# Two conditioned transformer blocks with attention and MLP over 16 sequences

A Trainium2 kernel in raw Bass, and a series of changes to it. Each change is traced through the code, then its result is given.

The kernel runs a single-head block and then a 16-head block over `B` = 16 sequences of 128 tokens, writing one instruction stream per engine and ordering them with named semaphores. In the second attention TensorE, ScalarE and VectorE each have their own `step(b)`, and GpSimd and SyncE their own loop over `b`: the tensor engine computes scores, transposed scores, weighted values, back transposes and the projection, ScalarE does the exponentials and PSUM copies, VectorE the maxima, normalisation and statistics, and GpSimd the residuals. The eight banks of `ps` are shared by many of these products, so every tensor write must wait for the ScalarE or VectorE read that went before it in the same bank. Small SBUF tiles such as `onT`, `on` and `attn` alternate between two buffers. SyncE spreads queries and keys and inserts the transposed row maxima by DMA.

## The inputs

The reference program's inputs, by name, type and shape:

~~~text
x: float32 [16, 128, 128]
cond_1024: float32 [16, 128]
mask_BxS_bk1: bool [16, 128]
L0_cond_norm1_w: float32 [128]
L0_cond_film1_w: float32 [128, 256]
L0_cond_film1_b: float32 [256]
L0_cond_q_w: float32 [128, 128]
L0_cond_q_b: float32 [128]
L0_cond_k_w: float32 [128, 128]
L0_cond_k_b: float32 [128]
L0_cond_v_w: float32 [128, 128]
L0_cond_v_b: float32 [128]
L0_cond_proj_w: float32 [128, 128]
L0_cond_proj_b: float32 [128]
L0_cond_norm2_w: float32 [128]
L0_cond_film2_w: float32 [128, 256]
L0_cond_film2_b: float32 [256]
L0_cond_mlp_w1: float32 [128, 512]
L0_cond_mlp_b1: float32 [512]
L0_cond_mlp_w2: float32 [512, 128]
L0_cond_mlp_b2: float32 [128]
L1_cond_qkv_w: float32 [384, 128]
L1_cond_qkv_b: float32 [384]
L1_cond_proj_w: float32 [128, 128]
L1_cond_proj_b: float32 [128]
L1_cond_fc1_w: float32 [512, 128]
L1_cond_fc1_b: float32 [512]
L1_cond_fc2_w: float32 [128, 512]
L1_cond_fc2_b: float32 [128]
L1_cond_ada_w: float32 [768, 128]
L1_cond_ada_b: float32 [768]
~~~

## The kernel

This version passes the check below. Parts that the changes do not touch are left out, as marked.

~~~python
from contextlib import ExitStack
import concourse.bass as bass
from concourse import mybir
F32 = mybir.dt.float32
F32R = mybir.dt.float32r
BF16 = mybir.dt.bfloat16
I32 = mybir.dt.int32
ALU = mybir.AluOpType
ACT = mybir.ActivationFunctionType
AX = mybir.AxisListType
B, N, C = 16, 128, 128
H, HD = 16, 8
F = 4 * C
FC = F // C
G = 4
EPS = 1e-6
MASKED = -1e9
MASK_ROW, MAX_ROW = HD, HD + 1
TILE = 32
LEAD = 7
_W = [("cond", B), ("film1", 2 * C), ("film2", 2 * C), ("cols0", 16), ("q", C), ("k", C), ("vt", C),
      ("proj", C), ("x_end", 0), ("mlp1", F), ("mlp2", F), ("m_end", 0), ("ada", 6 * C),
# ... lines 23 to 27 left out
W_ALL = _n
_R = [("proj_b", C), ("mlp_b2", C), ("proj1_b", C), ("fc2_b", C), ("gate_b", 2 * C)]
# ... lines 30 to 33 left out
R_ALL = _n
def build(nc, x, weights, rows, mask, gates, out):
    with ExitStack() as ctx:
        def sb(name, shape, dt=F32):
            return ctx.enter_context(nc.sbuf_tensor(name, shape, dt))
        def sem(name):
            return ctx.enter_context(nc.semaphore(name))
        W = sb("W", [128, W_ALL])
        R = sb("R", [128, R_ALL])
# ... lines 43 to 52 left out
        half = sb("half", [N, B])
        ident = sb("ident", [128, 128])
        xn = [sb(f"xn{u}", [N, G, C]) for u in range(2)]
        hT = [sb(f"hT{u}", [C, G, N]) for u in range(2)]
# ... lines 57 to 82 left out
        aug_rows = nc.dram_tensor("aug_rows", (3, B, N), F32, kind="Internal").ap()
# ... lines 84 to 94 left out
        rden = [sb(f"rden{u}", [N, 16]) for u in range(2)]
        on = [sb(f"on{u}", [N, 16, HD]) for u in range(2)]
        onT = [sb(f"onT{u}", [C, N]) for u in range(2)]
        attn = [sb(f"attn{u}", [N, C]) for u in range(2)]
        gated = [sb(f"gated{u}", [N, C]) for u in range(2)]
        ps = ctx.enter_context(nc.psum_tensor("ps", [128, 8, 512], F32))
        def bank(i):
            return ps[:, i, :].rearrange("p (g n) -> p g n", g=G)
        def w(name, size=C, at=0):
            a = W_AT[name] + at
            return W[:, a:a + size]
        def row(name, size=C, at=0):
            a = R_AT[name] + at
            return R[:, a:a + size]
        def col(name, j):
            return w(name, 1, j)
        COL = {"q_b": 0, "k_b": 1, "v_b": 2, "n1": 3, "n2": 4, "film1": 5, "film2": 7, "mlp_b1": 9}
        COL1 = {"ada": 0, "v_b": 6, "fc1": 7, "q_b": 11, "k_b": 12}
        names = """x_in0 x_in1 x_in2 x_in3 w_film w_attn0 w_ada w_mlp0 w_block1 rows_in mask_in mask_rin gate_out gate_in y_out
# ... lines 114 to 117 left out
            c_pow c_xb c_gp c_xc c_Tx c_h c_Q c_K c_V c_q c_k c_v c_qs c_ks
            c_S c_max c_NT c_nm c_nms0 c_nms1 c_T c_exp c_PV c_oT c_T2 c_rden c_on c_T3 c_onT c_pr c_at c_ga c_res c_st
            d_pow d_xn d_xb d_T d_h d_M1 d_gelu d_M2 d_gm d_gp d_res""".split()
        s = {n: sem(n) for n in names}
        PER_GROUP = 2 * G + 2
        def stats_end(k, g):
            return PER_GROUP * (G * k + g + 1)
        UP = (2, 3, 0, 1)
        K_BANK = (7, 6, 6, 6)
        V_BANK = (4, 6, 6, 6)
        block = ctx.enter_context(nc.Block())
        @block.sync
        def _(sp):
            sp.dma_start(xs[:, 0:G], x[:, 0:G]).then_inc(s["x_in0"], 16)
            for n, (a, b) in enumerate((("q", "x_end"), ("ada", "q1"), ("mlp1", "m_end"), ("q1", None))):
                a, b = W_AT[a], W_AT[b] if b else W_ALL
                sp.dma_start(W[:, a:b], weights[:, a:b]).then_inc(s[("w_attn0", "w_ada", "w_mlp0", "w_block1")[n]], 16)
                if n == 0:
# ... lines 136 to 150 left out
            def spread(to, of, g, signal):
                for r in range(4):
                    sp.dma_start(to[TILE * r:TILE * r + HD, :, G * g:G * g + G], of[TILE * r:TILE * r + TILE])\
                        .then_inc(s[signal], 16)
            def spread_q(g):
                sp.wait_ge(s["c_q"], g + 1)
                spread(q_pad, q_sb, g, "c_qs")
            def spread_k(g):
                sp.wait_ge(s["c_k"], g + 1)
                spread(k_pad, k_sb, g, "c_ks")
            def shift(b):
                sp.wait_ge(s["c_nm"], b + 1)
                sp.dma_start(q_pad[MAX_ROW:128:TILE, :, b], nmT[b % 2][:]).then_inc(s["c_nms" + "01"[b % 2]], 16)
            spread_q(0)
            spread_k(0)
            for b in range(B):
                shift(b)
                if b + G < B and b % G == 0:
                    spread_q(b // G + 1)
                if b + G < B and b % G == 1:
                    spread_k(b // G + 1)
            for n, (b, size) in enumerate(((0, G), (G, G), (2 * G, G), (3 * G, 2), (3 * G + 2, 2))):
                sp.wait_ge(s["d_res"], n + 1)
                sp.dma_start(out[:, b:b + size], xs[:, b:b + size]).then_inc(s["y_out"], 16)
            sp.wait_ge(s["y_out"], 5 * 16)
        @block.tensor
        def _(pe):
            mm = nc.tensor.matmul
            def transposes(dst, src, signal):
                for j in range(G):
                    ins = nc.tensor.transpose(dst[:, j], src[:, j], ident[:])
                ins.then_inc(signal, 1)
            def a_norm(g):
                pe.wait_ge(s["a_xn"], g + 1)
                transposes(bank(0), xn[g % 2], s["a_T"])
            def a_qk(g, n):
                if n == 0:
                    pe.wait_ge(s["a_h"], g + 1)
                mm(ps[:, 1 + n, :], w("qk"[n]), hT[g % 2][:], start=True, stop=True).then_inc(s[("a_Q", "a_K")[n]], 1)
            def a_value(g):
                pe.wait_ge(s["wvp_ok"], 1)
                for j in range(G):
                    ins = mm(bank(3)[:, j], hT[g % 2][:, j], wvp[:], start=True, stop=True, skip_group_check=True)
                ins.then_inc(s["a_V"], 1)
            def a_scores(g):
                u = g % 2
                pe.wait_ge(s["a_qT"], g + 1)
                pe.wait_ge(s["a_kT"], g + 1)
                for j in range(G):
                    ins = mm(bank(4 + 3 * u)[:, j], qT[u][:, j], kT[u][:, j], start=True, stop=True, skip_group_check=True)
                ins.then_inc(s["a_S"], 1)
                pe.wait_ge(s["a_v"], g + 1)
            def a_turn(g):
                pe.wait_ge(s["a_exp"], G * (g + 1))
                transposes(bank(5), p0[g % 2], s["a_PT"])
            def a_weighted(g):
                pe.wait_ge(s["a_pT"], g + 1)
                if g:
                    pe.wait_ge(s["a_res"], G * g)
                for j in range(G):
                    ins = mm(bank(6)[:, j], pT0[g % 2][:, j], v0[g % 2][:, j], start=True, stop=True, skip_group_check=True)
                ins.then_inc(s["a_PV"], 1)
            def m_norm(p, g, t_bank):
                pe.wait_ge(s[p + "xn"], g + 1)
                if g:
                    pe.wait_ge(s[p + "h"], g)
                transposes(bank(t_bank), xn[g % 2], s[p + "T"])
            def m_up(p, g, w1, h_bank, chunks=range(FC), some=slice(None)):
                for f in chunks[some]:
                    if f == chunks[0]:
                        pe.wait_ge(s[p + "h"], g + 1)
                    if g:
                        pe.wait_ge(s[p + "gelu"], FC * (g - 1) + chunks.index(f) + 1)
                    mm(ps[:, h_bank + f, :], w(w1, C, C * f), hT[g % 2][:], start=True, stop=True).then_inc(s[p + "M1"], 1)
            def m_down(p, g, w2, o_bank, js=range(G)):
                pe.wait_ge(s[p + "gelu"], FC * (g + 1))
                if p == "b_" and g:
                    pe.wait_ge(s["b_res"], g)
                if p == "d_" and g > 1:
                    pe.wait_ge(s["d_gm"], g - 1)
                for j in js:
                    for f in range(FC):
                        ins = mm(bank(o_bank)[:, j], hid[g % 2][:, f, j], w(w2, C, C * f),
                                 start=(f == 0), stop=(f == FC - 1), skip_group_check=True)
                    if j == G - 1 or (p == "d_" and j == G // 2 - 1):
                        ins.then_inc(s[p + "M2"], 1)
            def turn_x(b):
                pe.wait_ge(s["c_xc"], b + 1)
                nc.tensor.transpose(ps[:, 6, N * (b % G):N * (b % G) + N], xc[b % 4][:], ident[:]).then_inc(s["c_Tx"], 1)
            def project_q(g):
                pe.wait_ge(s["c_h"], G * (g + 1))
                mm(ps[:, 6, :], w("q1"), hc[g % 2][:], start=True, stop=True).then_inc(s["c_Q"], 1)
            def project_k(g):
                mm(ps[:, K_BANK[g], :], w("k1"), hc[g % 2][:], start=True, stop=True).then_inc(s["c_K"], 1)
            def project_v(g):
                for j in range(G):
                    ins = mm(bank(V_BANK[g])[:, j], hc[g % 2][:, j], w("v1"), start=True, stop=True,
                             skip_group_check=True)
                ins.then_inc(s["c_V"], 1)
            def scores(b):
                if b % G == 0:
                    pe.wait_ge(s["c_qs"], 64 * (b // G + 1))
                    pe.wait_ge(s["c_ks"], 64 * (b // G + 1))
                if b:
                    pe.wait_ge(s["c_max"], 2 * b)
                if b > 1:
                    pe.wait_ge(s["c_exp"], 2 * (b - 2) + 1)
                for t in range(4):
                    for r in range(4):
                        some = slice(TILE * r, TILE * r + TILE)
                        ins = mm(bank(r)[:, t], q_pad[some, t, b], k_pad[some, t, b], start=True, stop=True,
                                 skip_group_check=True)
                ins.then_inc(s["c_S"], 1)
            def scores_t(b):
                pe.wait_ge(s["c_nms" + "01"[b % 2]], 16 * (b // 2 + 1))
                if b + 1 < B:
                    pe.wait_ge(s["c_max"], 2 * (b + 1) + 1)
                else:
                    pe.wait_ge(s["c_exp"], 2 * (b - 1) + 1)
                if b == 0:
                    pe.wait_ge(s["b_res"], 4)
                    pe.wait_ge(s["c_v"], 1)
                else:
                    pe.wait_ge(s["c_oT"], b)
                if b > 1:
                    pe.wait_ge(s["c_onT"], b - 1)
                for t in range(4):
                    for r in range(4):
                        some = slice(TILE * r, TILE * r + TILE)
                        ins = mm(bank((0, 1, 4, 5)[r])[:, t], k_pad[some, t, b], q_pad[some, t, b], start=True, stop=True,
                                 skip_group_check=True)
                ins.then_inc(s["c_T"], 1)
            def turn_maxima(b):
                pe.wait_ge(s["c_max"], 2 * b + 2)
                nc.tensor.transpose(ps[0:16, 7, 3 * N:4 * N], nm[b % 2][:], ident[:]).then_inc(s["c_NT"], 1)
            def weighted(b):
                pe.wait_ge(s["c_exp"], 2 * b + 2)
                pe.wait_ge(s["c_v"], b // G + 1)
                v = vx[b // G % 2][:, b % G].rearrange("n (e j s c) -> n e j s c", e=2, j=4, s=2)
                p = pT[b % 2].rearrange("n (e s) j q -> n e j s q", e=2)
                for e in range(2):
                    for s2 in range(2):
                        for j in range(4):
                            ins = mm(ps[32 * j:32 * j + 32, 5, N * e:N * e + N], v[:, e, j, s2], p[:, e, j, s2],
                                     start=(s2 == 0), stop=(s2 == 1), skip_group_check=True)
                ins.then_inc(s["c_PV"], 1)
            def back_a(b):
                pe.wait_ge(s["c_oT"], b + 1)
                if b:
                    pe.wait_ge(s["c_at"], b)
                for e in range(2):
                    ins = nc.tensor.transpose(ps[:, 7, 128 * e:128 * e + 128], oT[b % 2][:, e], ident[:])
                ins.then_inc(s["c_T2"], 1)
            def back_b(b):
                pe.wait_ge(s["c_on"], b + 1)
                pe.wait_ge(s["c_exp"], min(2 * (b + 1) + 2, 2 * B))
                nc.tensor.transpose(ps[:, 4, 0:N], on[b % 2][:].rearrange("n h d -> n (h d)"), ident[:]).then_inc(s["c_T3"], 1)
            def back_c(b):
                pe.wait_ge(s["c_onT"], b + 1)
                pe.wait_ge(s["c_nm"], min(b + 3, B))
                pe.wait_ge(s["c_on"], min(b + 1, B))
                mm(ps[:, 7, 3 * N:3 * N + C], onT[b % 2][:], w("proj1"), start=True, stop=True).then_inc(s["c_pr"], 1)
            def step(b):
                if b < B:
                    scores(b)
                if 0 <= b - 3 < B:
                    back_b(b - 3)
                if 0 <= b - 2 < B:
                    weighted(b - 2)
                if b and b + LEAD < B:
                    if b % G == 1:
                        pe.wait_ge(s["c_q"], b // G + 2)
                    elif b % G == 2:
                        pe.wait_ge(s["c_k"], b // G + 2)
                    elif b % G == 3:
                        pe.wait_ge(s["c_v"], b // G + 2)
                    turn_x(b + LEAD)
                if 0 <= b - 3 < B:
                    back_c(b - 3)
                if b == B:
                    m_up("d_", 0, "fc1", 0, UP, slice(0, 2))
                if 0 <= b - 1 < B:
                    scores_t(b - 1)
                if 0 <= b - 2 < B:
                    back_a(b - 2)
                if b < B:
                    turn_maxima(b)
                if b % G < 3 and b // G + 1 < B // G:
                    g = b // G + 1
                    pe.wait_ge(s["c_h"], min(b + LEAD + 1, B))
                    if b % G == 0:
                        project_q(g)
                    elif b % G == 1:
                        pe.wait_ge(s["c_q"], g + 1)
                        project_k(g)
                    else:
                        pe.wait_ge(s["c_k"], g + 1)
                        project_v(g)
            pe.wait_ge(s["w_film"], 16)
            for j in range(4):
                ins = mm(ps[:, 7, B * j:B * j + B], w(("film1", "film2")[j // 2], C, C * (j % 2)), w("cond", B),
                         start=(j == 0), stop=True, skip_group_check=True)
            ins.then_inc(s["film_mm"], 1)
            pe.wait_ge(s["ident_ok"], 2)
            a_norm(0)
            pe.wait_ge(s["w_attn0"], 16)
            mm(ps[:, 6, 0:C], w("vt"), w("proj"), start=True, stop=True).then_inc(s["wvp_mm"], 1)
            pe.wait_ge(s["bcol_ok"], 1)
            mm(ps[:, 5, 0:C], bcol[:], w("proj"), start=True, stop=True).then_inc(s["wvp_mm"], 1)
            a_qk(0, 0)
            a_norm(1)
            a_qk(0, 1)
            a_value(0)
            a_scores(0)
            for g in range(3):
                a_qk(g + 1, 0)
                a_qk(g + 1, 1)
# ... lines 368 to 422 left out
            m_norm("d_", 1, 6)
            pe.wait_ge(s["c_exp"], 2 * B - 1)
            m_up("d_", 0, "fc1", 0, UP, slice(2, 4))
            step(B + 1)
# ... lines 427 to 429 left out
            m_norm("d_", 2, 6)
            pe.wait_ge(s["c_at"], B)
            m_down("d_", 0, "fc2", 7)
            m_up("d_", 2, "fc1", 0, UP)
# ... lines 434 to 440 left out
        def _(act):
            a = nc.scalar.activation
            act.dma_start(W[:, 0:W_AT["q"]], weights[:, 0:W_AT["q"]]).then_inc(s["w_film"], 16)
            act.dma_start(R[:, :], rows.partition_broadcast(128)).then_inc(s["rows_in"], 16)
            act.dma_start(mask_i, mask.rearrange("b n -> (b n)").partition_broadcast(128)).then_inc(s["mask_in"], 16)
            act.dma_start(mask_ri[:], mask).then_inc(s["mask_rin"], 16)
            act.wait_ge(s["w_film"], 16)
            a(cond_e[:], w("cond", B), ACT.Exp, scale=-1.0).then_inc(s["silu_e"], 1)
            def affine(p, g, k, src):
                act.wait_ge(s[p + "T"], g + 1)
                for j in range(G):
                    b = G * g + j
                    ins = a(hT[g % 2][:, j], src[:, j], ACT.Identity, bias=shift[:, k, b:b + 1],
                            scale=scale[:, k, b:b + 1])
                ins.then_inc(s[p + "h"], 1)
            def a_kv(g):
                act.wait_ge(s["a_K"], g + 1)
                a(kT[g % 2][:], bank(2), ACT.Identity, bias=col("cols0", COL["k_b"])).then_inc(s["a_kT"], 1)
                act.wait_ge(s["a_V"], g + 1)
                a(v0[g % 2][:], bank(3), ACT.Copy).then_inc(s["a_v"], 1)
            def a_exp(g):
                u = g % 2
                act.wait_ge(s["a_max"], g + 1)
                for j in range(G):
                    a(p0[u][:, j], bank(4 + 3 * u)[:, j], ACT.Exp, bias=amax[:, u, j:j + 1],
                      accum_out=aden[:, u, j:j + 1]).then_inc(s["a_exp"], 1)
            act.wait_ge(s["film_ok"], 2)
            affine("a_", 0, 0, bank(0))
            act.wait_ge(s["wvp_mm"], 1)
            a(wvp[:], ps[:, 6, 0:C], ACT.Copy).then_inc(s["wvp_ok"], 1)
            affine("a_", 1, 0, bank(0))
            a_kv(0)
            a_exp(0)
            for g in range(1, 4):
                a_kv(g)
                if g < 3:
                    affine("a_", g + 1, 0, bank(0))
                else:
                    affine("b_", 0, 1, bank(4))
                a_exp(g)
            def gelus(p, g, func, bcols, bat, h_bank, chunks=range(FC), some=slice(None)):
                for f in chunks[some]:
                    act.wait_ge(s[p + "M1"], FC * g + chunks.index(f) + 1)
                    if g > 1:
                        act.wait_ge(s[p + "M2"], (g - 1) * (2 if p == "d_" else 1))
                    a(hid[g % 2][:, f], bank(h_bank + f), func, bias=col(bcols, bat + f)).then_inc(s[p + "gelu"], 1)
            gelus("b_", 0, ACT.Gelu, "cols0", COL["mlp_b1"], 0)
            affine("b_", 1, 1, bank(4))
            gelus("b_", 1, ACT.Gelu, "cols0", COL["mlp_b1"], 0)
            affine("b_", 2, 1, bank(4))
            gelus("b_", 2, ACT.Gelu, "cols0", COL["mlp_b1"], 0)
            affine("b_", 3, 1, bank(4))
            def front_h(b):
                act.wait_ge(s["c_Tx"], {0: G, G: LEAD + 1}.get(b, b + 1))
                act.wait_ge(s["ada_ok"], 1)
                a(hc[b // G % 2][:, b % G], bank(6)[:, b % G], ACT.Identity, bias=shift[:, 2, b:b + 1],
                  scale=scale[:, 2, b:b + 1]).then_inc(s["c_h"], 1)
            def front_k(g):
                act.wait_ge(s["c_K"], g + 1)
                if g:
                    act.wait_ge(s["c_ks"], 64 * g)
                a(k_sb[:], bank(K_BANK[g]), ACT.Identity, bias=col("cols1", COL1["k_b"])).then_inc(s["c_k"], 1)
            def front_v(g):
                act.wait_ge(s["c_V"], g + 1)
                v = ps[:, V_BANK[g], :].rearrange("n (a k d) -> n a k d", k=2, d=HD)
                slots = vx[g % 2][:].rearrange("n b (a z) -> n (b a) z", z=64)
                for k in range(2):
                    ins = a(slots[:, :, 48 * k:48 * k + HD], v[:, :, k], ACT.Copy)
                ins.then_inc(s["c_v"], 1)
            def weights_of(b, e):
                act.wait_ge(s["c_T"], b + 1)
                a(pT[b % 2][:, 2 * e:2 * e + 2], ps[:, 4 * e:4 * e + 2, :].rearrange("n r (t q) -> n r t q", t=4),
                  ACT.Exp, scale=HD ** -0.5).then_inc(s["c_exp"], 1)
            def turned_o(b):
                act.wait_ge(s["c_T3"], b + 1)
                a(onT[b % 2][:], ps[:, 4, 0:N], ACT.Copy).then_inc(s["c_onT"], 1)
            def back_o(b):
                act.wait_ge(s["c_PV"], b + 1)
                a(oT[b % 2][:], ps[:, 5, 0:2 * N].rearrange("p (e n) -> p e n", e=2), ACT.Copy).then_inc(s["c_oT"], 1)
            def projected(b):
                act.wait_ge(s["c_pr"], b + 1)
                if b > 1:
                    act.wait_ge(s["c_ga"], b - 1)
                a(attn[b % 2][:], ps[:, 7, 3 * N:3 * N + C], ACT.Copy).then_inc(s["c_at"], 1)
            def step(b):
                if 0 <= b - 2 < B - 1:
                    weights_of(b - 2, 1)
                if b % G == 2 and b // G + 1 < B // G:
                    front_k(b // G + 1)
                elif b % G == 3 and b // G + 1 < B // G:
                    front_v(b // G + 1)
                if 0 <= b - 3 < B:
                    turned_o(b - 3)
                if 0 <= b - 2 < B:
                    back_o(b - 2)
                if b and b + LEAD < B:
                    front_h(b + LEAD)
                if 0 <= b - 3 < B:
                    projected(b - 3)
                if 0 <= b - 1 < B:
                    weights_of(b - 1, 0)
            gelu = ACT.Gelu_apprx_tanh
            def d_gelus(g, some=slice(None)):
                gelus("d_", g, gelu, "cols1", COL1["fc1"], 0, UP, some)
            for b in range(G):
                front_h(b)
            front_k(0)
            gelus("b_", 3, ACT.Gelu, "cols0", COL["mlp_b1"], 0)
            act.wait_ge(s["c_vinit"], 2)
            front_v(0)
            for b in range(G, 2 * G):
                front_h(b)
            act.wait_ge(s["spare_ok"], 1)
            a(spare[:], spare[:], ACT.Exp)
            for b in range(B):
                step(b)
            affine("d_", 0, 3, bank(6))
            step(B)
            weights_of(B - 1, 1)
            affine("d_", 1, 3, bank(6))
            d_gelus(0, slice(0, 1))
            step(B + 1)
            d_gelus(0, slice(1, 2))
            step(B + 2)
            d_gelus(0, slice(2, 4))
            d_gelus(1)
            affine("d_", 2, 3, bank(6))
            d_gelus(2)
            affine("d_", 3, 3, bank(6))
            d_gelus(3)
        @block.vector
        def _(dve):
            v = nc.vector
            v.memset(half[:], -0.5).then_inc(s["half_ok"], 1)
            v.memset(spare[:], 0.0).then_inc(s["spare_ok"], 1)
            v.memset(q_pad[:].rearrange("p t b n -> p (t b n)"), 0.0).then_inc(s["pad_zero"], 1)
            def statistics(k, g):
# ... lines 578 to 588 left out
                if k < 2:
                    v.tensor_tensor(mean_sq[:], agg[:, :, 0], agg[:, :, 0], ALU.mult).then_inc(ok, 1)
                    dve.wait_ge(ok, base + 2 * G + 1)
                    v.scalar_tensor_tensor(out=ve, in0=agg[:, :, 1], scalar=EPS, in1=mean_sq[:], op0=ALU.add, op1=ALU.add)\
                        .then_inc(ok, 1)
                else:
                    v.tensor_copy(mean[:, 0, G * g:G * g + G], agg[:, :, 0]).then_inc(ok, 1)
                    v.tensor_scalar(ve, agg[:, :, 1], EPS, None, ALU.add).then_inc(ok, 1)
            def d_norm(g):
                dve.wait_ge(s["d_pow"], g + 1)
                if g > 1:
                    dve.wait_ge(s["d_T"], g - 1)
                for j in range(G):
                    b = G * g + j
                    ins = v.tensor_scalar(xn[g % 2][:, j], xs[:, b], mean[:, 1, b:b + 1], rstd[:, 3, b:b + 1],
                                          ALU.subtract, ALU.mult)
                ins.then_inc(s["d_xn"], 1)
# ... lines 606 to 624 left out
            def a_q(g):
                dve.wait_ge(s["a_Q"], g + 1)
                v.tensor_scalar(qT[g % 2][:], bank(1), col("cols0", COL["q_b"]), C ** -0.5, ALU.add, ALU.mult)\
                    .then_inc(s["a_qT"], 1)
            def a_max(g):
                u = g % 2
                dve.wait_ge(s["a_S"], g + 1)
                v.tensor_reduce(amax[:, u, :], bank(4 + 3 * u), AX.X, ALU.max, negate=True).then_inc(s["a_max"], 1)
            def a_turn(g):
                dve.wait_ge(s["a_PT"], g + 1)
                v.tensor_copy(pT0[g % 2][:], bank(5)).then_inc(s["a_pT"], 1)
            def a_residual(g):
                u = g % 2
                dve.wait_ge(s["a_exp"], G * (g + 1))
                v.reciprocal(arden[:, u, :], aden[:, u, :]).then_inc(s["a_rden"], 1)
                dve.wait_ge(s["a_rden"], g + 1)
                dve.wait_ge(s["a_xb"], g + 1)
                dve.wait_ge(s["a_PV"], g + 1)
                for j in range(G):
                    b = G * g + j
                    v.scalar_tensor_tensor(out=xs[:, b], in0=bank(6)[:, j], scalar=arden[:, u, j:j + 1], in1=xb[:, b],
                                           op0=ALU.mult, op1=ALU.add).then_inc(s["a_res"], 1)
# ... lines 647 to 670 left out
            def b_residual(g):
                b = G * g
                dve.wait_ge(s["b_M2"], g + 1)
                dve.wait_ge(s["b_xb"], g + 1)
                v.tensor_tensor(xs[:, b:b + G], bank(5), xb[:, b:b + G], ALU.add).then_inc(s["b_res"], 1)
                dve.wait_ge(s["b_res"], g + 1)
            def d_residual(g, j, n):
                b = G * g + j
                dve.wait_ge(s["d_M2"], 2 * g + (j + n) // 2)
                rows = slice(j, j + n)
                o = bank(6 if n < G and j else (7, 5)[g % 2])[:, rows]
                v.tensor_tensor(gmul[g % 2][:, rows], o, gate[:, b:b + n, 1, :], ALU.mult).then_inc(s["d_gm"], 1)
                dve.wait_ge(s["d_gm"], g + 1 + j // 2)
                dve.wait_ge(s["d_xb"], g + 1)
                v.tensor_tensor(xs[:, b:b + n], gmul[g % 2][:, rows], xb[:, b:b + n], ALU.add).then_inc(s["d_res"], 1)
            dve.wait_ge(s["ada_mm"], 1)
            for n, j in enumerate((1, 4, 0, 3)):
                dst = scale[:, 2 + n, :] if n < 2 else shift[:, n, :]
                ins = v.tensor_scalar(dst, ps[:, 7, B * n:B * n + B], col("cols1", COL1["ada"] + j),
                                      1.0 if n < 2 else 0.0, ALU.add, ALU.add)
            ins.then_inc(s["ada_ok"], 1)
            v.tensor_tensor(gate_rows[:].rearrange("b g c -> b (g c)"), ps[0:B, 7, C:3 * C], row("gate_b", 2 * C)[0:B, :],
# ... lines 693 to 696 left out
            def front_q(g):
                dve.wait_ge(s["c_Q"], g + 1)
                dve.wait_ge(s["maskb_ok"], 1)
                if g:
                    dve.wait_ge(s["c_qs"], 64 * g)
                v.scalar_tensor_tensor(out=q_sb[:], in0=bank(6), scalar=col("cols1", COL1["q_b"]),
                                       in1=mask_b[:, G * g:G * g + G], op0=ALU.add, op1=ALU.mult).then_inc(s["c_q"], 1)
            def maxima(b):
                dve.wait_ge(s["c_S"], b + 1)
                for e in range(2):
                    v.tensor_reduce(nm[b % 2][:, 8 * e:8 * e + 8],
                                    ps[:, 2 * e:2 * e + 2, :].rearrange("n r (t k) -> n (r t) k", t=4), AX.X, ALU.max,
                                    negate=True).then_inc(s["c_max"], 1)
            def turned_max(b):
                dve.wait_ge(s["c_NT"], b + 1)
                v.tensor_copy(nmT[b % 2][:], ps[0:16, 7, 3 * N:4 * N]).then_inc(s["c_nm"], 1)
            def normalise(b):
                o = ps[:, 7, 0:256].rearrange("n (h z) -> n h z", z=16)
                dve.wait_ge(s["c_T2"], b + 1)
                v.reciprocal(rden[b % 2][:], o[:, :, HD]).then_inc(s["c_rden"], 1)
                dve.wait_ge(s["c_rden"], b + 1)
                v.tensor_tensor(on[b % 2][:], o[:, :, 0:HD], rden[b % 2][:].unsqueeze(2).broadcast_to((N, 16, HD)), ALU.mult)\
                    .then_inc(s["c_on"], 1)
            def next_statistics(b):
                dve.wait_ge(s["c_res"], b + 1)
                v.bn_stats(bn_c[:], xs[:, b]).then_inc(s["c_st"], 1)
                dve.wait_ge(s["c_st"], 4 * b + 1)
                v.bn_aggr(agg_c[:], bn_c[:]).then_inc(s["c_st"], 1)
                dve.wait_ge(s["c_st"], 4 * b + 2)
                v.tensor_scalar(var_eps[:, 3, b:b + 1], agg_c[:, 1:2], EPS, None, ALU.add).then_inc(s["c_st"], 1)
                v.tensor_copy(mean[:, 1, b:b + 1], agg_c[:, 0:1]).then_inc(s["c_st"], 1)
            def step(b):
                if b < B:
                    maxima(b)
                    turned_max(b)
                if 0 <= b - 2 < B:
                    normalise(b - 2)
                if b % G == 0 and b // G + 1 < B // G:
                    front_q(b // G + 1)
                if 0 <= b - 4 < B:
                    next_statistics(b - 4)
            b_residual(1)
            front_q(0)
            statistics(2, 1)
            b_residual(2)
            statistics(2, 2)
            b_residual(3)
            statistics(2, 3)
            for b in range(B - 1):
                step(b)
            d_norm(0)
            step(B - 1)
            d_norm(1)
            for b in range(B, B + 4):
                step(b)
                if b == B + 1:
                    d_norm(2)
            d_norm(3)
            for g in range(3):
                d_residual(g, 0, G)
            d_residual(3, 0, 2)
            d_residual(3, 2, 2)
        @block.gpsimd
        def _(pool):
            p = nc.gpsimd
            p.memset(ident[:], 0.0).then_inc(s["ident_ok"], 1)
            pool.wait_ge(s["ident_ok"], 1)
            p.affine_select(out=ident[:], in_=ident[:], compare_op=ALU.not_equal, fill=1.0, base=0,
                            pattern=[[-1, 128]], channel_multiplier=1).then_inc(s["ident_ok"], 1)
            p.memset(aug[:, 2, :], 1.0).then_inc(s["aug_ok"], 1)
            p.memset(k_pad[:].rearrange("p t b n -> p (t b n)"), 0.0).then_inc(s["pad_zero"], 1)
            def root(k, g, signal):
                if k < 3:
                    pool.wait_ge(s["stats_ok"], stats_end(k, g))
                else:
                    pool.wait_ge(s["c_st"], 4 * G * (g + 1))
                pool.wait_ge(s["half_ok"], 1)
                p.tensor_tensor(rstd[:, k, G * g:G * g + G], var_eps[:, k, G * g:G * g + G], half[:, 0:G], ALU.pow)\
                    .then_inc(signal, 1)
            def bias_add(g, bias, signal):
                b = G * g
                p.tensor_tensor(xb[:, b:b + G], xs[:, b:b + G], bias.unsqueeze(1).broadcast_to((N, G, C)), ALU.add)\
                    .then_inc(signal, 1)
            def norm(k, g, p_):
                root(k, g, s[p_ + "pow"])
                pool.wait_ge(s[p_ + "pow"], g + 1)
                if g > 1:
                    pool.wait_ge(s[p_ + "T"], g - 1)
                elif k == 1:
                    pool.wait_ge(s["a_T"], g + 3)
                for j in range(G):
                    b = G * g + j
                    ins = p.tensor_scalar(xn[g % 2][:, j], xs[:, b], rstd[:, k, b:b + 1], 0.0, ALU.mult, ALU.add)
                ins.then_inc(s[p_ + "xn"], 1)
            norm(0, 0, "a_")
            pool.wait_ge(s["ident_ok"], 2)
            pool.wait_ge(s["w_film"], 16)
            p.tensor_scalar(bcol[:], ident[:], 0.0, col("cols0", COL["v_b"]), ALU.mult, ALU.add).then_inc(s["bcol_ok"], 1)
            norm(0, 1, "a_")
            pool.wait_ge(s["bias_ok"], 1)
# ... lines 797 to 810 left out
            def next_bias(g):
                pool.wait_ge(s["a_res"], G * (g + 1))
                bias_add(g, row("mlp_b2"), s["b_xb"])
# ... lines 814 to 816 left out
            pool.wait_ge(s["w_ada"], 16)
            p.tensor_scalar(bcol1[:], ident[:], 0.0, col("cols1", COL1["v_b"]), ALU.mult, ALU.add).then_inc(s["bcol_ok"], 1)
            pool.wait_ge(s["mask_rin"], 16)
            p.tensor_scalar(aug[:, 0, :], mask_ri[:], 1.0, 0.0, ALU.mult, ALU.add).then_inc(s["aug_ok"], 1)
            p.tensor_scalar(aug[:, 1, :], mask_ri[:], -MASKED, MASKED, ALU.mult, ALU.add).then_inc(s["aug_ok"], 1)
            norm(1, 1, "b_")
            next_bias(1)
            pool.wait_ge(s["mask_in"], 16)
            p.tensor_scalar(mask_b[:].rearrange("p b n -> p (b n)"), mask_i, 1.0, 0.0,
                            ALU.mult, ALU.add).then_inc(s["maskb_ok"], 1)
            norm(1, 2, "b_")
            next_bias(2)
            norm(1, 3, "b_")
            next_bias(3)
            def front_x(b):
                pool.wait_ge(s["c_pow"], b // G + 1)
                if b > 3:
                    pool.wait_ge(s["c_Tx"], b - 3)
                p.tensor_scalar(xc[b % 4][:], xs[:, b], mean[:, 0, b:b + 1], rstd[:, 2, b:b + 1], ALU.subtract, ALU.mult)\
                    .then_inc(s["c_xc"], 1)
            def prepare(b):
                p.tensor_tensor(gtmp[:, b % 2], gate[:, b, 0, :], pbias1[:], ALU.mult).then_inc(s["c_gp"], 1)
                pool.wait_ge(s["c_gp"], b + 1)
                p.tensor_tensor(xb[:, b], xs[:, b], gtmp[:, b % 2], ALU.add).then_inc(s["c_xb"], 1)
            def residual(b):
                pool.wait_ge(s["c_at"], b + 1)
                p.tensor_tensor(gated[b % 2][:], attn[b % 2][:], gate[:, b, 0, :], ALU.mult).then_inc(s["c_ga"], 1)
                pool.wait_ge(s["c_ga"], b + 1)
                pool.wait_ge(s["c_xb"], b + 1)
                p.tensor_tensor(xs[:, b], gated[b % 2][:], xb[:, b], ALU.add).then_inc(s["c_res"], 1)
            for b in range(LEAD + 1):
                if b % G == 0:
                    root(2, b // G, s["c_pow"])
                front_x(b)
            pool.wait_ge(s["gate_in"], 16)
            pool.wait_ge(s["pbias_ok"], 1)
            for b in range(B + 3):
                if b + LEAD + 1 < B:
                    if (b + LEAD + 1) % G == 0:
                        root(2, (b + LEAD + 1) // G, s["c_pow"])
                    front_x(b + LEAD + 1)
                if b < B:
                    prepare(b)
                if 0 <= b - 3 < B:
                    residual(b - 3)
                    if (b - 3) % G == 0 and b > 3:
                        root(3, (b - 3) // G - 1, s["d_pow"])
            def d_bias(g):
                b = G * g
                pool.wait_ge(s["c_res"], b + G)
                p.tensor_tensor(gtmp[:], gate[:, b:b + G, 1, :], row("fc2_b").unsqueeze(1).broadcast_to((N, G, C)),
                                ALU.mult).then_inc(s["d_gp"], 1)
                pool.wait_ge(s["d_gp"], g + 1)
                p.tensor_tensor(xb[:, b:b + G], xs[:, b:b + G], gtmp[:], ALU.add).then_inc(s["d_xb"], 1)
                pool.wait_ge(s["d_xb"], g + 1)
            d_bias(0)
            root(3, 3, s["d_pow"])
            for g in range(1, 4):
                d_bias(g)
def kernel(**inputs):
    import numpy as np
    import concourse.bacc as bacc
    from concourse.bass_utils import run_bass_kernel_spmd
    a = {k: np.asarray(v) for k, v in inputs.items()}
    l0 = {k[8:]: v for k, v in a.items() if k.startswith("L0_cond_")}
    l1 = {k[8:]: v for k, v in a.items() if k.startswith("L1_cond_")}
    def columns(*vectors):
        cols = np.concatenate([v.reshape(-1, 128) for v in vectors]).T
        return np.concatenate([cols, np.zeros((128, 16 - cols.shape[1]), np.float32)], axis=1)
    r, d, t = np.meshgrid(np.arange(4), np.arange(HD), np.arange(4), indexing="ij")
    order = ((r // 2 * 8 + 2 * t + r % 2) * HD + d).reshape(-1)
    packed = {
        "cond": a["cond_1024"].T, "film1": l0["film1_w"], "film2": l0["film2_w"],
        "cols0": columns(l0["q_b"], l0["k_b"], l0["v_b"], l0["norm1_w"], l0["norm2_w"], l0["film1_b"],
                         l0["film2_b"], l0["mlp_b1"]),
        "q": l0["q_w"], "k": l0["k_w"], "vt": l0["v_w"].T, "proj": l0["proj_w"], "mlp1": l0["mlp_w1"],
        "mlp2": l0["mlp_w2"].reshape(FC, 128, C).transpose(1, 0, 2).reshape(128, F),
        "ada": l1["ada_w"].T,
        "cols1": columns(l1["ada_b"], l1["qkv_b"][2 * C:], l1["fc1_b"], l1["qkv_b"][order], l1["qkv_b"][C + order]),
        "q1": l1["qkv_w"][order].T, "k1": l1["qkv_w"][C + order].T, "v1": l1["qkv_w"][2 * C:].T,
        "proj1": l1["proj_w"].T, "fc1": l1["fc1_w"].T,
        "fc2": l1["fc2_w"].T.reshape(FC, 128, C).transpose(1, 0, 2).reshape(128, F),
    }
    ada_b = l1["ada_b"].reshape(6, C)
    in_map = {
        "x": np.ascontiguousarray(a["x"].transpose(1, 0, 2)),
# ... lines 903 to 908 left out
    aps = [nc.dram_tensor(n, v.shape, mybir.dt.from_np(v.dtype), kind="ExternalInput").ap() for n, v in in_map.items()]
    gates = nc.dram_tensor("gates", (B, 2 * C), F32, kind="Internal").ap()
    out = nc.dram_tensor("out", (N, B, C), F32, kind="ExternalOutput").ap()
# ... lines 912 to 915 left out
~~~

## The check

Each version is built for the chip and then run in the instruction-level simulator with its race detector on. The run must end, and the outputs must be finite and agree with the reference within bounds. A version can fail by a data race (a PSUM bank conflict among them), a semaphore race, a deadlock, NaN or inf, wrong values, a read of memory that it has not written, or a refusal by the build. The simulator fills memory that was never written with NaN and refuses most reads of bytes that still belong to an earlier tile.

## Change 1, to the kernel above

~~~diff
--- before.py
+++ after.py
@@ -272,8 +272,6 @@
                     pe.wait_ge(s["c_v"], 1)
                 else:
                     pe.wait_ge(s["c_oT"], b)
-                if b > 1:
-                    pe.wait_ge(s["c_onT"], b - 1)
                 for t in range(4):
                     for r in range(4):
                         some = slice(TILE * r, TILE * r + TILE)
~~~

The change removes the wait on `c_onT` from `scores_t(b)` on the tensor engine and leaves its other waits as they are. Two things are to be checked: whether `turned_o(b - 2)` has finished reading bank 4 of `ps` before `scores_t(b)` writes that bank, and whether `back_o(b - 1)` has finished reading bank 5 before `scores_t(b)` writes it.

`turned_o(b - 2)` reads `ps[:, 4, 0:N]` and its increment brings `c_onT` to b - 1. `scores_t(b)` runs in the tensor engine's `step(b + 1)`, and for b from 2 to 15 that step calls `back_c(b - 2)` first. `back_c` opens with `pe.wait_ge(s["c_onT"], b + 1)`, which for the argument b - 2 asks for b - 1, the very count of the removed line. The tensor stream is therefore already past that read when it writes bank 4. For b of 0 and 1 the removed line did nothing.

`back_o(b - 1)` reads `ps[:, 5, 0:2 * N]` and brings `c_oT` to b. The kept line `pe.wait_ge(s["c_oT"], b)` stands in `scores_t(b)` itself, so bank 5 is free. The other reader of banks 4 and 5, `weights_of(b - 1, 1)`, brings `c_exp` to 2b, and `weighted(b - 1)`, earlier in the same step, waits for 2b. All increments are unchanged, so every remaining wait is still met.

Verdict: it passes the check.

Result: the version passed the check.

## Change 2, on top of change 1

This one passes the check and is taken as given; a later change starts from it.

~~~diff
--- before.py
+++ after.py
@@ -295,26 +295,29 @@
             def back_a(b):
                 pe.wait_ge(s["c_oT"], b + 1)
                 if b:
-                    pe.wait_ge(s["c_at"], b)
+                    pe.wait_ge(s["c_at"], b - 1 if b < B - 2 else b)
+                    pe.wait_ge(s["c_onT"], b)
                 for e in range(2):
                     ins = nc.tensor.transpose(ps[:, 7, 128 * e:128 * e + 128], oT[b % 2][:, e], ident[:])
                 ins.then_inc(s["c_T2"], 1)
             def back_b(b):
                 pe.wait_ge(s["c_on"], b + 1)
-                pe.wait_ge(s["c_exp"], min(2 * (b + 1) + 2, 2 * B))
-                nc.tensor.transpose(ps[:, 4, 0:N], on[b % 2][:].rearrange("n h d -> n (h d)"), ident[:]).then_inc(s["c_T3"], 1)
+                nc.tensor.transpose(ps[:, 7, 2 * N:3 * N], on[b % 2][:].rearrange("n h d -> n (h d)"), ident[:]).then_inc(s["c_T3"], 1)
             def back_c(b):
                 pe.wait_ge(s["c_onT"], b + 1)
-                pe.wait_ge(s["c_nm"], min(b + 3, B))
-                pe.wait_ge(s["c_on"], min(b + 1, B))
+                pe.wait_ge(s["c_nm"], min(b + 4, B))
                 mm(ps[:, 7, 3 * N:3 * N + C], onT[b % 2][:], w("proj1"), start=True, stop=True).then_inc(s["c_pr"], 1)
             def step(b):
                 if b < B:
                     scores(b)
-                if 0 <= b - 3 < B:
+                if b >= B:
                     back_b(b - 3)
+                    if b == B:
+                        back_c(B - 4)
                 if 0 <= b - 2 < B:
                     weighted(b - 2)
+                if 0 <= b - 3 < B - 3:
+                    back_b(b - 3)
                 if b and b + LEAD < B:
                     if b % G == 1:
                         pe.wait_ge(s["c_q"], b // G + 2)
@@ -323,7 +326,9 @@
                     elif b % G == 3:
                         pe.wait_ge(s["c_v"], b // G + 2)
                     turn_x(b + LEAD)
-                if 0 <= b - 3 < B:
+                if 0 <= b - 4 < B - 4:
+                    back_c(b - 4)
+                if b >= B:
                     back_c(b - 3)
                 if b == B:
                     m_up("d_", 0, "fc1", 0, UP, slice(0, 2))
@@ -511,7 +516,9 @@
                   ACT.Exp, scale=HD ** -0.5).then_inc(s["c_exp"], 1)
             def turned_o(b):
                 act.wait_ge(s["c_T3"], b + 1)
-                a(onT[b % 2][:], ps[:, 4, 0:N], ACT.Copy).then_inc(s["c_onT"], 1)
+                if b:
+                    act.wait_ge(s["c_pr"], b)
+                a(onT[b % 2][:], ps[:, 7, 2 * N:3 * N], ACT.Copy).then_inc(s["c_onT"], 1)
             def back_o(b):
                 act.wait_ge(s["c_PV"], b + 1)
                 a(oT[b % 2][:], ps[:, 5, 0:2 * N].rearrange("p (e n) -> p e n", e=2), ACT.Copy).then_inc(s["c_oT"], 1)
@@ -527,13 +534,19 @@
                     front_k(b // G + 1)
                 elif b % G == 3 and b // G + 1 < B // G:
                     front_v(b // G + 1)
-                if 0 <= b - 3 < B:
+                if b == B:
+                    projected(B - 4)
+                if b >= B:
                     turned_o(b - 3)
                 if 0 <= b - 2 < B:
                     back_o(b - 2)
+                if 0 <= b - 3 < B - 3:
+                    turned_o(b - 3)
+                if 0 <= b - 4 < B - 4:
+                    projected(b - 4)
                 if b and b + LEAD < B:
                     front_h(b + LEAD)
-                if 0 <= b - 3 < B:
+                if b >= B:
                     projected(b - 3)
                 if 0 <= b - 1 < B:
                     weights_of(b - 1, 0)
~~~

## Change 3, on top of change 2

~~~diff
--- before.py
+++ after.py
@@ -744,7 +744,11 @@
                     normalise(b - 2)
                 if b % G == 0 and b // G + 1 < B // G:
                     front_q(b // G + 1)
-                if 0 <= b - 4 < B:
+                if 0 <= b - 5 < B and b < B:
+                    next_statistics(b - 5)
+                if b >= B:
+                    if b == B:
+                        next_statistics(B - 5)
                     next_statistics(b - 4)
             b_residual(1)
             front_q(0)
@@ -868,10 +872,11 @@
                     front_x(b + LEAD + 1)
                 if b < B:
                     prepare(b)
-                if 0 <= b - 3 < B:
-                    residual(b - 3)
-                    if (b - 3) % G == 0 and b > 3:
-                        root(3, (b - 3) // G - 1, s["d_pow"])
+                for k in (b - 4,) if b < B else (B - 4, B - 3) if b == B else (b - 3,):
+                    if k >= 0:
+                        residual(k)
+                        if k % G == 0 and k:
+                            root(3, k // G - 1, s["d_pow"])
             def d_bias(g):
                 b = G * g
                 pool.wait_ge(s["c_res"], b + G)
~~~

The change runs `next_statistics` on the vector engine and `residual` on GpSimd one step later until step `B`, where each handles two blocks. Two things are to be checked: whether `root(3, 2)`, placed between `residual(B - 4)` and `residual(B - 3)`, can have its `c_st` wait met, and whether `d_norm(g)` finds `d_pow` and the statistics of its group complete.

`root(3, 2)` waits for `c_st` at 4 * 4 * 3 = 48, which `next_statistics(11)` completes. That call is first of the two in vector step 16 and waits for `c_res` 12, given by `residual(11)` in GpSimd's iteration 15. Before it the vector queue holds `d_norm(1)`, needing `d_pow` 2 from `root(3, 1)` in iteration 12, and `normalise(14)`, which leads through `back_a(14)` and `projected(13)` to `c_ga` 12, also `residual(11)`. None of these needs `residual(13)`, so the root passes. `residual(12)` has already given `next_statistics(12)` its `c_res` 13.

`d_norm(g)` waits for `d_pow` at g + 1, and `root(3, g)` raises it only after `c_st` reaches 16 * (g + 1), all four blocks of the group. `root(3, 0)` follows `residual(4)` in iteration 8 and needs block 3, done in vector step 8, well before `d_norm(0)` ahead of step 15. `d_norm(2)` follows step 17, after block 11. `root(3, 3)` follows the loop and needs `c_st` 64, reached in step 19, just before `d_norm(3)`. Every group is complete when it is read.

Verdict: it passes the check.

Result: the version passed the check.

## Change 4, on top of change 1

~~~diff
--- before.py
+++ after.py
@@ -295,7 +295,8 @@
             def back_a(b):
                 pe.wait_ge(s["c_oT"], b + 1)
                 if b:
-                    pe.wait_ge(s["c_at"], b)
+                    pe.wait_ge(s["c_at"], b - 1 if b < B - 2 else b)
+                    pe.wait_ge(s["c_onT"], b)
                 for e in range(2):
                     ins = nc.tensor.transpose(ps[:, 7, 128 * e:128 * e + 128], oT[b % 2][:, e], ident[:])
                 ins.then_inc(s["c_T2"], 1)
@@ -531,9 +532,13 @@
                     turned_o(b - 3)
                 if 0 <= b - 2 < B:
                     back_o(b - 2)
+                if 0 <= b - 3 < B - 3:
+                    turned_o(b - 3)
+                if 0 <= b - 4 < B - 4:
+                    projected(b - 4)
                 if b and b + LEAD < B:
                     front_h(b + LEAD)
-                if 0 <= b - 3 < B:
+                if b >= B:
                     projected(b - 3)
                 if 0 <= b - 1 < B:
                     weights_of(b - 1, 0)
~~~

The change rewrites `back_a`'s waits on `c_at` and `c_onT`, adds a `turned_o(b - 3)` call and a `projected(b - 4)` call to the scalar engine's `step`, and limits `projected(b - 3)` to the tail. Two things are to be checked: whether `c_onT` rises exactly once per block, and whether `projected` runs once for every block, so that `c_at` reaches `B`.

Scalar `step(3)` now calls `turned_o(0)` twice, under the kept `if 0 <= b - 3 < B:` and again after `back_o(1)` under `if 0 <= b - 3 < B - 3:`. `c_onT` thus rises by 2 for each of blocks 0 to 12. The first call brings it to 1 and releases `back_c(0)`, which reads `onT[0]` on the tensor engine. The second waits for `c_T3` 1, already met, and writes `onT[0]` again. Between them `back_o(1)` waits for `c_PV` 2 from `weighted(1)`, but the tensor order in step 3 is `back_b(0)`, `weighted(1)`, `turn_x(10)`, `back_c(0)`. That count says nothing of `back_c(0)`, and no wait on `c_pr` stands before the second write. The matmul's operand can be rewritten while it is read.

`projected(b - 4)` covers blocks 0 to 11 in steps 4 to 15, and `projected(b - 3)` covers 13 to 15 from step 16. Block 12 is skipped, so `c_at` cannot reach 16, and `back_a(14)` would already stall wanting 14 with 13 given. That lies in step 16; the write to `onT[0]` comes in step 3.

Verdict: it fails with a data race.

Result: the version failed with a data race.

~~~text
RaceCondition: Single-core race (core 0)
WRITE(onT0) without proper synchronization with prior op READ(onT0) which is PE instruction #355, but this WRITE is only synchronized with PE instructions through #353.
Prior Instruction I-640 :  PE Matmult wait:S[c_on]>=1 out=[dt.float32@ps_set+3968:[[4096, 128], [1, 128]]] in=[dt.float32@W_set+3248:[[4400, 128], [1, 128]], dt.float32@onT0_set:[[128, 128], [1, 128]]] start_tensor_calc=True stop_tensor_calc=True tile_size=(128, 128) tile_position=(0, 0)  update:S[c_pr]++1
Current Instruction I-1941 : ACT Activation wait:S[c_T3]>=1 out=[dt.float32@onT0_set:[[128, 128], [1, 128]]] in=[dt.float32@ps_set+2048:[[4096, 128], [1, 128]], 0, 1, 0] func=ActivationFunctionType.Copy  update:S[c_onT]++1
~~~
